# A change to a kernel

A Trainium2 kernel in Tile. Each change is traced through the code before it is run; then its result is given, and at the end why.

## The inputs

From the reference program:

~~~python
kernel_name = 'mk_adj_resnorm_d2_adj_64_36567a'
def setup_inputs(seed: int = 0):
    np.random.seed(seed)
    _w = jnp.asarray
    def _rec_inputs():
        import jax
        import jax.numpy as jnp
        _gk = jax.random.key(seed)
        x = -0.0002928 + 1 * jax.random.normal(jax.random.fold_in(_gk, 1), (8, 2048, 64), jnp.float32)
        _w = (1.0 + jnp.arange(2048, dtype=jnp.float32)) ** -0.5
        _w = _w / _w.mean()
        _pij = jnp.clip(0.00390625 * _w[:, None] * _w[None, :], 0.0, 1.0)
        _a = jax.random.uniform(jax.random.fold_in(_gk, 2), (2048, 2048)) < _pij
        _a = jnp.logical_or(_a, jnp.swapaxes(_a, -1, -2))
        _a = jnp.logical_or(_a, jnp.eye(2048, dtype=bool))
        _af = _a.astype(jnp.float32)
        _af = _af / jnp.maximum(_af.sum(-1, keepdims=True), 1.0)
        adj = _af
        return x, adj
    x, adj = _rec_inputs()
    def _L0_gnn_setup():
        import jax, jax.numpy as jnp
        import numpy as np
        key = jax.random.key(seed)
        ks = jax.random.split(key, 5)
        B, N, IN, OUT, K, D = (32, 2048, 64, 64, 3, 16)
        x = jax.random.normal(ks[0], (B, N, IN), dtype=jnp.float32)
        A = jax.random.uniform(ks[1], (N, N), dtype=jnp.float32)
        A = A / jnp.sum(A, axis=-1, keepdims=True)
        embedding = jax.random.normal(ks[2], (N, D), dtype=jnp.float32) * 0.3
        weight = jax.random.normal(ks[3], (D, K, IN, OUT), dtype=jnp.float32) * 0.1
        bias = jax.random.normal(ks[4], (D, OUT), dtype=jnp.float32) * 0.1
        return {'x': x, 'A': A, 'embedding': embedding, 'weight': weight, 'bias': bias}
    _L0_gnn_all = _L0_gnn_setup()
    _L0_gnn_in = {k: v for k, v in _L0_gnn_all.items() if k in ('embedding', 'weight', 'bias', )}
    del _L0_gnn_all
    def _L1_gnn_setup():
        import jax, jax.numpy as jnp
        import numpy as np
        CHEB_K = 3
        EMBED_DIM = 16
        DIM_IN = 64
        DIM_OUT = 64
        key = jax.random.key(seed)
        k1, k2, k3, k4, k5 = jax.random.split(key, 5)
        B, N, C, D = (32, 2048, DIM_IN, EMBED_DIM)
        x = jax.random.normal(k1, (B, N, C), dtype=jnp.float32)
        node_embeddings = jax.random.normal(k2, (N, D), dtype=jnp.float32)
        lap = jax.random.normal(k3, (N, N), dtype=jnp.float32) / jnp.sqrt(jnp.float32(N))
        weights_pool = jax.random.normal(k4, (D, CHEB_K + 1, C, DIM_OUT), dtype=jnp.float32) * 0.05
        bias_pool = jax.random.normal(k5, (D, DIM_OUT), dtype=jnp.float32) * 0.05
        return {'x': x, 'node_embeddings': node_embeddings, 'lap': lap, 'weights_pool': weights_pool, 'bias_pool': bias_pool}
    _L1_gnn_all = _L1_gnn_setup()
    _L1_gnn_in = {k: v for k, v in _L1_gnn_all.items() if k in ('node_embeddings', 'weights_pool', 'bias_pool', )}
    del _L1_gnn_all
    return {
        "x": x,
        "adj": adj,
        "L0_gnn_embedding": _L0_gnn_in["embedding"],
        "L0_gnn_weight": _L0_gnn_in["weight"],
        "L0_gnn_bias": _L0_gnn_in["bias"],
        "L1_gnn_node_embeddings": _L1_gnn_in["node_embeddings"],
        "L1_gnn_weights_pool": _L1_gnn_in["weights_pool"],
        "L1_gnn_bias_pool": _L1_gnn_in["bias_pool"],
    }
~~~

## The kernel

This version passes the check below. Parts that the changes do not touch are left out, as marked.

~~~python
from contextlib import ExitStack
from itertools import islice
import concourse.bass as bass
import concourse.tile as tile
from concourse import mybir
from concourse.masks import make_identity
from concourse._compat import with_exitstack
F32 = mybir.dt.float32
F32R = mybir.dt.float32r
AF = mybir.ActivationFunctionType
ALU = mybir.AluOpType
AX = mybir.AxisListType
P = 128
N = 2048
B = 8
C = 64
D = 16
NJ = N // P
BC = B * C
NB = 256
NBLK = N // NB
SB = NB // P
BQ = BC // P
GROUPS = NB * B // P
LN_EPS = 1e-5
V0 = C // 2
V1 = C // 4
class Pinned:
    def __init__(self, tc, engine):
        self._tc, self._engine = tc, engine
    def __getattr__(self, name):
        f = getattr(self._engine, name)
        def call(*args, **kwargs):
            return self._tc.keep_in_program_order(f(*args, **kwargs))
        return call
@with_exitstack
def two_graph_layers(ctx: ExitStack, tc: tile.TileContext, x, x_t, adj_b, adj_q, layers, out):
    nc = tc.nc
    PSUM = bass.MemoryType.PSUM
    pe, dve, act, pool = (Pinned(tc, e) for e in (nc.tensor, nc.vector, nc.scalar, nc.gpsimd))
    sp = Pinned(tc, nc.sync)
    const = ctx.enter_context(tc.tile_pool(name="const", bufs=1))
    feat = ctx.enter_context(tc.tile_pool(name="feat", bufs=1))
    stream = ctx.enter_context(tc.tile_pool(name="stream", bufs=4))
    wgt = ctx.enter_context(tc.tile_pool(name="wgt", bufs=1))
    two = ctx.enter_context(tc.tile_pool(name="two", bufs=2))
    one = ctx.enter_context(tc.tile_pool(name="one", bufs=1))
    three = ctx.enter_context(tc.tile_pool(name="three", bufs=3))
    small = ctx.enter_context(tc.tile_pool(name="small", bufs=2))
    dram = ctx.enter_context(tc.tile_pool(name="dram", bufs=1, space=bass.MemoryType.DRAM))
    ps_acc = ctx.enter_context(tc.tile_pool(name="ps_acc", bufs=2, space=PSUM))
    ps_big = ctx.enter_context(tc.tile_pool(name="ps_big", bufs=3, space=PSUM))
    def heads(t):
        return t.rearrange("p (b c) -> p b c", b=B)
    def big(name):
        return ps_big.tile([P, 2, 512], F32, tag="big", name=name)
    def copy(i, dst, src):
        if i % 2:
            act.activation(dst, src, AF.Copy)
        else:
            dve.tensor_copy(dst, src)
    x_all = feat.tile([P, NJ, BC], F32, tag="x", name="x")
    X = [x_all[:, j, :] for j in range(NJ)]
    u_all = feat.tile([P, NJ, BC], F32, tag="u", name="u")
    U = [u_all[:, j, :] for j in range(NJ)]
    def halves(a, h, lo):
        dve.tensor_copy(h, a)
        dve.tensor_tensor(lo, a, h.bitcast(F32), op=ALU.subtract)
        return h.bitcast(F32), lo.bitcast(F32)
    def units(x):
        return x.rearrange("p j x -> p (j x)").rearrange("p (v x) -> p v x", v=8)
    raw_weights, written = {}, set()
    def load_weights(li, kk, c, room=None):
        part = slice(8 * c, 8 * c + 8)
        a = room[0] if room else one.tile([P, 8, P], F32, tag="sq", name="wraw")
        act.dma_start(out=a, in_=layers[li][1][kk][:, part, :])
        third = None
        if kk == 0:
            third = room[1] if room else three.tile([P, 8, C], F32, tag="f2k", name="wthird")
            act.dma_start(out=third, in_=layers[li][2][:, part, :])
        raw_weights[li, kk, c] = a, third
    for c, slabs in enumerate((range(13), range(13, NJ), (), ())):
        for j in slabs:
            act.dma_start(out=X[j], in_=x[j * P:(j + 1) * P, :])
        load_weights(0, 0, c, (units(u_all[:, 4 + 3 * c:6 + 3 * c, :]), units(u_all[:, 6 + 3 * c:7 + 3 * c, :])))
    raw = []
    for li, (emb_t, _, _, bias) in enumerate(layers):
        e = two.tile([P, NB], F32, tag="acc", name="eraw")
        pool.dma_start(out=e, in_=emb_t.rearrange("d (c n) -> (d c) n", c=NBLK))
        b = three.tile([D, C], F32, tag="f2k", name="braw")
        pool.dma_start(out=b, in_=bias)
        raw.append((e, b))
    idle = one.tile([P, P], F32, tag="wsplit", name="idle")
    dve.memset(idle, 0.0)
    ps = big("pi")
    for _ in range(7):
        pe.matmul(ps[:, 0, 0:P], idle, idle, start=True, stop=True)
    ident = const.tile([P, P], F32, tag="ident", name="ident")
    make_identity(nc, ident)
    w_room = wgt.tile([P, NB * C], F32, tag="w", name="w")
    eps = const.tile([P, 1], F32, tag="eps", name="eps")
    nc.vector.memset(eps, LN_EPS)
    mask = const.tile([P, 4], F32, tag="mask", name="mask")
    e2 = [const.tile([P, NB], F32R, tag=f"e2{i}", name=f"e2{i}") for i in range(2)]
    e25 = const.tile([P, NB], F32R, tag="e25", name="e25")
    bst = [const.tile([P, C], F32R, tag=f"bst{i}", name=f"bst{i}") for i in range(2)]
    s1 = const.tile([P, N], F32R, tag="s1", name="s1")
    for t in (*bst, s1):
        nc.gpsimd.memset(t.bitcast(F32), 0.0)
    cst = const.tile([P, NJ], F32, tag="cst", name="cst")
    inv = const.tile([P, NJ, 2], F32, tag="inv", name="inv")
    estk = []
    for li, (e, b) in enumerate(raw):
        hl = three.tile([P, 8, P], F32R, tag="wst", name="hl")
        eh = halves(e, hl[:, 0:2, :].rearrange("p a n -> p (a n)"), hl[:, 2:4, :].rearrange("p a n -> p (a n)"))
        hb = three.tile([D, 2, C], F32R, tag="f2k", name="hb")
        bh = halves(b, hb[:, 0, :], hb[:, 1, :])
        ed = dram.tile([4 * D, N], F32, tag=f"ed{li}", name=f"ed{li}")
        for q in range(4):
            pool.dma_start(out=ed[q * D:(q + 1) * D, :].rearrange("d (c n) -> (d c) n", c=NBLK), in_=eh[q % 2])
            pool.dma_start(out=bst[li][q * D:(q + 1) * D, :].bitcast(F32), in_=bh[q // 2])
        estk.append(ed)
    dve.tensor_reduce(mask, ident.rearrange("p (q n b) -> p n q b", q=4, n=4), AX.XY, ALU.add)
    wd = {k: [dram.tile([P, 8, P], F32, tag=f"wd{k}{c}", name=f"wd{k[0]}{k[1]}{c}") for c in range(v // 8)]
          for k, v in {(0, 0): V0, (0, 1): V1, (1, 0): V0, (1, 1): V0}.items()}
    def split_weights(part, li, kk, c, room=None):
        if part == 0:
# ... lines 128 to 133 left out
            s = room() if room else one.tile([P, 8, P], F32R, tag="row", name="wsplit")
            dve.tensor_copy(s, a)
            raw_weights[li, kk, c] = a, s
            return
        a, s = raw_weights[li, kk, c]
        r = 32 if part == 1 else 96
        dve.tensor_tensor(s[r:r + 32, :, :], a[r:r + 32, :, :], s[r:r + 32, :, :].bitcast(F32), op=ALU.subtract)
        if part == 2:
            if (li, kk) == (0, 0):
                wst.ready.append(s)
            else:
                store_weights(li, kk, c)
    def store_weights(li, kk, c):
        pool.dma_start(out=wd[li, kk][c], in_=raw_weights[li, kk, c][1].bitcast(F32))
        written.add(((li, kk), c))
    bxd = {(li, j): dram.tile([NB * B, C], F32, tag=f"bx{li}{j}", name=f"bx{li}{j}")
           for li in range(2) for j in range(NBLK)}
    pd = {(li, j): dram.tile([P, GROUPS * C], F32, tag=f"pd{li}{j}", name=f"pd{li}{j}")
          for li in range(2) for j in range(NBLK)}
    x1d = [dram.tile([NB * B, C], F32, tag=f"x1d{j}", name=f"x1d{j}") for j in range(NBLK)]
    sd = [dram.tile([4, P, NJ // 2, P], F32, tag=f"sd{j}", name=f"sd{j}") for j in range(NBLK)]
    ud = [dram.tile([P, SB, BC], F32, tag=f"ud{j}", name=f"ud{j}") for j in range(NBLK)]
    zd = [dram.tile([C, NB, B], F32, tag=f"zd{j}", name=f"zd{j}") for j in range(NBLK)]
    cd = [dram.tile([2, SB, P], F32, tag=f"cd{j}", name=f"cd{j}") for j in range(NBLK)]
    def load_u(blocks):
        for j in blocks:
            sp.dma_start(out=u_all[:, 2 * j:2 * j + 2, :], in_=ud[j])
    def rows_of(t):
        return t.rearrange("(s p) o -> p s o", p=P)
    def load_s1():
        for q in range(4):
            pool.dma_start(out=s1[q * D:(q + 1) * D, :].bitcast(F32), in_=estk[1][(q // 2) * D:(q // 2 + 1) * D, :])
    plain = {("A0", 0), ("A0", 1), ("B0", 0), ("A1", 0), ("Z1", 0)}
    factors = {1: (("quarter", (0, 0)), "A11", "B11"), 2: (("quarter", (0, 1)), "A12", "B21"), 3: (("sum", 3), "A12", "B22"),
               4: (("quarter", (1, 1)), "A22", "T4"), 5: (("sum", 0), "A21", "T1"), 6: (("sum", 1), "A22", "T2"),
               7: (("sum", 2), "A11", "T3")}
    orders = {("V1", 0): (1, 2, 3, 4, 7, 6, 5), ("V1", NBLK - 1): (1, 4, 7, 6, 5, 2, 3)}
    usual = (1, 4, 7, 2, 6, 5, 3)
    class Ahead:
        def __init__(self, bufs, new, load, order, written=None):
            self.bufs, self.new, self.load, self.written = bufs, new, load, written
            self.order, self.ready, self.held = list(order), [], 0
        def fill(self):
            while (len(self.ready) + self.held < self.bufs and self.order
                   and (self.written is None or self.order[0] in self.written)):
                t = self.new()
                self.load(t, self.order.pop(0))
                self.ready.append(t)
        def next(self):
            self.fill()
            return self.ready.pop(0)
    def load_adj(t, key):
        kind, j, i = key
        src = {"plain": lambda: adj_b[j][:, 4 * i:4 * i + 4, :], "quarter": lambda: adj_q[j][i],
               "sum": lambda: sd[j][i]}[kind]()
        if key == ("plain", 0, 0):
            for m in range(4):
                sp.dma_start(out=t[:, m * NB:(m + 1) * NB], in_=src[:, m, :])
        else:
            sp.dma_start(out=t, in_=src.rearrange("p k n -> p (k n)"))
    quarters = [("quarter", at) for at in ((0, 0), (1, 1), (1, 0), (0, 1))]
    adj = Ahead(4, lambda: stream.tile([P, 4 * NB], F32, tag="a", name="a"), load_adj,
                [key for phase in ("A0", "B0", "A1") for j in range(NBLK)
                 for key in ([("plain", j, i) for i in range(NJ // 4)] if (phase, j) in plain
                             else [(kind, j, i) for kind, i in (quarters if phase == "A0" else
                                                           [factors[p][0] for p in usual])])])
    def load_last_phase():
        adj.order += [(kind, j, i) for j in range(NBLK) for kind, i in (factors[p][0] for p in orders.get(("V1", j), usual))]
        adj.fill()
    wst = Ahead(3, lambda: three.tile([P, 8, P], F32R, tag="wst", name="wst"),
                lambda t, kc: sp.dma_start(out=t.bitcast(F32), in_=wd[kc[0]][kc[1]]),
                [(k, c) for k in ((0, 0), (0, 1), (1, 0), (1, 1)) for _ in range(NBLK)
                 for c in range((V1 if k == (0, 1) else V0) // 8)], written)
    class Stage:
        def __init__(self, n, phase, j):
            self.n, self.phase, self.j = n, phase, j
            self.li, self.kk = int(phase[1]), int(phase[0] != "A")
            self.half = phase == "B0"
            self.plain = (phase, j) in plain
            self.wide = phase == "Z1" and j >= 2
            self.narrow = phase == "Z1" and j == 1
            self.length = 64 if self.plain else 56
            self.units = C // 2 if self.half else C
            self.e2 = e2[n % 2]
            self.t = self.sq = None
            self.dev = {}
        def load_e(self):
            cols = slice(self.j * NB, (self.j + 1) * NB)
            if self.narrow:
                self.e2 = e25
            for h in range(2):
                pool.dma_start(out=self.e2[64 * h:64 * h + 64, :].bitcast(F32), in_=estk[self.li][:, cols])
            if self.phase == "Z1":
                self.c = (one.tile([P, 2, NB], F32, tag="wraw", name="c") if self.j == 2
                          else two.tile([P, 2, NB], F32, tag="c", name="c"))
                pool.dma_start(out=self.c, in_=cd[self.j].rearrange("k s p -> k (s p)").partition_broadcast(P))
        def load_acc(self):
            self.acc = two.tile([P, GROUPS, C], F32, tag="acc", name="acc")
            if self.kk == 0:
                pool.dma_start(out=self.acc, in_=rows_of(bxd[self.li, self.j]))
            else:
                pool.dma_start(out=self.acc, in_=pd[self.li, self.j].rearrange("p (s o) -> p s o", o=C))
        def features(self):
            if self.t is None:
                self.t = two.tile([P, NB, B], F32, tag="t", name="t")
            return self.t
        def load_xt(self):
            t = self.features()
            pool.dma_start(out=t[0:C, :, :], in_=x_t[:, self.j * NB:(self.j + 1) * NB, :])
        def bias(self):
            ps = big("pb")
            for s in range(SB):
                pe.matmul(ps[:, s, 0:C], self.e2[:, s * P:(s + 1) * P], bst[self.li], start=True, stop=True)
            for s in range(SB):
                j = SB * self.j + s
                bx = three.tile([P, BC], F32, tag="f2k", name="bx")
                dve.tensor_tensor(heads(bx), heads(X[j]), ps[:, s, None, 0:C].to_broadcast([P, B, C]), op=ALU.add)
                rows = bxd[self.li, self.j].rearrange("(n b) o -> n b o", b=B)[s * P:(s + 1) * P]
                pool.dma_start(out=rows, in_=heads(bx))
        def weights(self, g0, g1):
            if g0 == 0:
                self.w = w_room[:, 0:NB * self.units].rearrange("p (n o) -> p n o", n=NB)
            made = []
            for g in range(g0, g1):
                if g % 4 == 0:
                    self.ws = wst.next()
                ps = big("pw").rearrange("p h (v n) -> p h v n", n=NB)
                for i in range(2):
                    for h in range(2):
                        r = slice(64 * h, 64 * h + 64)
                        pe.matmul(ps[:, h, i, :], self.ws[r, 2 * (g % 4) + i, :], self.e2[r, :],
                                  start=True, stop=True)
                made.append(ps)
            if g1 == self.units // 4:
                wst.fill()
            for g, ps in zip(range(g0, g1), made):
                dst = self.w[:, :, 4 * g:4 * g + 4].rearrange("p n (v h) -> p n v h", h=2)
                copy(0 if self.n and g % (8 if self.phase == "A0" else 3) == (2 if self.phase == "A0" else 1) else 1, dst, ps.rearrange("p h v n -> p n v h"))
        def apply(self, c):
            ps = big("po")
            s0 = 4 * c
            t = self.t.rearrange("p n b -> p (n b)")
            for s in range(4):
                for q in range(4):
                    n0 = (s0 + s) * 16 + 4 * q
                    rows, nodes = slice(n0 * B, n0 * B + 32), slice(n0, n0 + 4)
                    if self.half:
                        for h in range(2):
                            r = slice(64 * h, 64 * h + 64)
                            pe.matmul(ps[32 * q:32 * q + 32, h, s * P:(s + 1) * P], t[r, rows],
                                      self.w[r, nodes, :].rearrange("p n o -> p (n o)"), start=True, stop=True)
                    else:
                        psv = ps.rearrange("p a (s x) -> p (a s) x", s=2)
                        pe.matmul(psv[32 * q:32 * q + 32, s, :], t[:, rows],
                                  self.w[:, nodes, :].rearrange("p n o -> p (n o)"), start=True, stop=True)
            acc = self.acc[:, s0:s0 + 4, :]
            for i in range(4):
                if self.half:
                    for h in range(2):
                        dst = acc[:, :, 32 * h:32 * h + 32]
                        src = ps[:, h, :].rearrange("p (s n o) -> p s n o", s=4, n=4)[:, :, i, :]
                        dve.scalar_tensor_tensor(dst, src, mask[:, i:i + 1], dst, op0=ALU.mult, op1=ALU.add)
                else:
                    src = ps.rearrange("p a (s n o) -> p (a s) n o", s=2, n=4)[:, :, i, :]
                    dve.scalar_tensor_tensor(acc, src, mask[:, i:i + 1], acc, op0=ALU.mult, op1=ALU.add)
        def post(self, part, s0=0, s1=GROUPS):
            a = self.acc[:, s0:s1, :]
            flat = a.rearrange("p s o -> p (s o)")
            g = s1 - s0
            if self.kk == 0:
                if part == 0:
                    pool.dma_start(out=pd[self.li, self.j], in_=flat)
                return
            if part == 0:
                mean = small.tile([P, GROUPS], F32, tag="mean", name="mean")[:, 0:g]
# ... lines 309 to 311 left out
                if self.sq is None:
                    self.sq = one.tile([P, GROUPS, C], F32, tag="sq", name="sq")
                act.activation(self.sq[:, s0:s1, :].rearrange("p s o -> p (s o)"), flat, AF.Square)
            elif part == 1:
                dev = small.tile([P, GROUPS], F32, tag="dev", name="dev")[:, 0:g]
                dve.tensor_reduce(dev, self.sq[:, s0:s1, :], AX.X, ALU.add)
                act.activation(dev, dev, AF.Sqrt, bias=eps, scale=1.0 / C)
                self.dev[s0] = dev
            else:
                rstd = small.tile([P, GROUPS], F32, tag="rstd", name="rstd")[:, 0:g]
                dve.reciprocal(rstd, self.dev[s0])
                dve.tensor_tensor(a, a, rstd[:, :, None].to_broadcast([P, g, C]), op=ALU.mult)
                if self.li == 1:
                    rows = slice(self.j * NB * B + s0 * P, self.j * NB * B + s1 * P)
                    (pool if s1 - s0 == GROUPS else sp).dma_start(out=rows_of(out[rows, :]), in_=a)
                    return
                pool.dma_start(out=rows_of(x1d[self.j][s0 * P:s1 * P, :]), in_=a)
        def load_x(self, slabs):
            nodes = x1d[self.j].rearrange("(n b) o -> n (b o)", b=B)
            for s in slabs:
                pool.dma_start(out=X[SB * self.j + s], in_=nodes[s * P:(s + 1) * P, :])
        def turn(self, k, feature=None):
            slabs = X[SB * self.j:SB * self.j + SB] if feature == "x" else self.slabs
            order = list(range(SB) if feature == "x" or self.phase == "A0" else reversed(range(SB)))
            ps = big("pt")
            psv = ps.rearrange("p a (q n) -> p (a q) n", n=P)
            for s in order:
                for q in range(BQ):
                    pe.transpose(psv[:, s * BQ + q, :], slabs[s][:, q * P:(q + 1) * P], ident)
            t = self.features()
            for s in order:
                for par in range(2):
                    src = psv[64 * par:64 * par + 64, s * BQ:(s + 1) * BQ, :]
                    copy(s, t[64 * k:64 * k + 64, s * P:(s + 1) * P, par::2], src.rearrange("p q n -> p n q"))
        def product(self):
            if self.wide:
                if self.j % 2 == 0:
                    self.rest = self.pair[1].rest = self.strassen(X)
                    return islice(self.rest, self.length)
                return self.rest
            if self.narrow:
                return self.strassen(X)
            if self.phase == "Z1":
                return self.turned(X, self.softmax())
            if self.kk:
                return self.turned(U, self.loaded()) if self.plain else self.strassen(U)
            if self.n == 0 or (self.phase, self.j) == ("A0", NBLK - 1):
                self.slabs = U[SB * self.j:SB * self.j + SB]
            else:
                made = one.tile([P, SB, BC], F32, tag="wraw", name="u")
                self.slabs = [made[:, s, :] for s in range(SB)]
            return self.straight(X) if self.plain else self.strassen(X)
        def softmax(self):
            for p in range(8):
                yield [self.p[p][:, i, :] for i in range(2)]
        def loaded(self):
            for _ in range(NJ // 4):
                self.a = a = adj.next().rearrange("p (m n) -> p m n", n=NB)
                yield [a[:, i, :] for i in range(4)]
        def accumulator(self, name):
            return ps_acc.tile([P, BC], F32, tag="acc", name=name)
        def straight(self, right):
            accs = [self.accumulator("pu") for _ in range(SB)]
            for m0 in range(0, NJ, 4):
                self.a = adj.next().rearrange("p (m n) -> p m n", n=NB)
                pairs = [(s, m) for s in range(SB) for m in range(m0, m0 + 4)]
                if self.n == 0 and m0 < NJ - 4:
                    pairs.sort(key=lambda at: at[1])
                for s, m in pairs:
                    pe.matmul(accs[s], self.a[:, m - m0, s * P:(s + 1) * P], right[m],
                              start=(m == 0), stop=(m == NJ - 1))
                    yield 2
                    if m == NJ - 1:
                        copy(s if self.n else 1, self.slabs[s], accs[s])
            self.store_u()
        def store_u(self):
            if self.kk == 0 and self.slabs[0] is not U[-SB]:
                for s in range(SB):
                    (sp if self.li else pool).dma_start(out=ud[self.j][:, s, :], in_=self.slabs[s])
        def strassen(self, right):
            half = BC // 2
            k_slab = NJ // 2
            sums = self.sums
            rights = {"B11": lambda k: right[2 * k][:, 0:half], "B21": lambda k: right[2 * k + 1][:, 0:half],
                      "B22": lambda k: right[2 * k + 1][:, half:BC]}
            for i in range(4):
                rights[f"T{i + 1}"] = lambda k, i=i: sums[i](k)
            order = orders.get((self.phase, self.j), usual)
            if self.wide:
                temps = [three.tile([P, BC], F32, tag="f2k", name="temp") for _ in range(3)]
                mine = {f"A{h + 1}{t + 1}": self.pair[h].quarters[t] for h in range(2) for t in range(2)}
            else:
                room = one.tile([P, 4, half], F32, tag="wsplit", name="temps")
                temps = [room[:, i, :] for i in range(4)]
                mine = {f"A{h + 1}{t + 1}": self.halves[h, t] for h in range(2) for t in range(2)} if self.narrow else {}
            nodes = NB if self.wide else P
            streamed = self.phase == "A0"
            inside = streamed or self.wide or self.narrow
            def quarter(name):
                if streamed:
                    mine[name] = adj.next()
                    adj.held += 1
            def sum_of_a(i, name, a, b, op):
                dve.tensor_tensor(mine[name], mine[a], mine[b], op=op)
                if streamed:
                    pool.dma_start(out=sd[self.j][i].rearrange("p k n -> p (k n)"), in_=mine[name])
            def times(p):
                _, left, what = factors[p]
                acc = self.accumulator(f"p{p}")[:, 0:2 * nodes]
                a = (mine[left] if inside else adj.next()).rearrange("p (k n) -> p k n", n=nodes)
                for k in range(k_slab):
                    start, stop = k == 0, k == k_slab - 1
                    if self.kk:
                        for q in range(2):
                            pe.matmul(acc[:, q * nodes:(q + 1) * nodes], rights[what](k)[:, q * P:(q + 1) * P],
                                      a[:, k, :], start=(start and q == 0), stop=(stop and q == 1))
                            yield nodes / NB
                    else:
                        pe.matmul(acc, a[:, k, :], rights[what](k), start=start, stop=stop)
                        yield 1
                return acc
            def add(dst, a, b, op=ALU.add):
                if not isinstance(dst, tuple):
                    dve.tensor_tensor(dst, a, b, op=op)
# ... lines 436 to 496 left out
        def used(self, what):
            first = {"T4": 0, "T1": 4, "T2": 8, "T3": 12}.get(what)
            if (self.phase, self.j) in (("A0", NBLK - 1), ("Z1", NBLK - 2)) and first is not None:
                load_u(range(first // 2, min(first // 2 + 2, NBLK - 1 + self.li)))
        def repeat(self, s):
            if self.wide:
                self.pair[s].store_z()
            if self.narrow and s == 0:
                self.store_z()
            if self.half:
                t = self.t[:, s * P:(s + 1) * P, :]
                if self.j == NBLK - 1:
                    act.copy(t[64:128, :, :], t[0:64, :, :])
                else:
                    pool.dma_start(out=t[64:128, :, :], in_=t[0:64, :, :])
        def turned(self, stationary, moving):
            accs = [self.accumulator("pz").rearrange("p (q n) -> p q n", n=NB) for _ in range(2)]
            m0 = 0
# ... lines 515 to 527 left out
            for s in range(SB):
                self.repeat(s)
        def turned_half(self, i, acc):
            t = self.features()
            for par in range(2):
                r = slice(64 * par, 64 * par + 64)
                src = acc[r, :, :].rearrange("p q n -> p n q")
                at = slice(par + 4 * i, par + 4 * i + 3, 2)
                if self.phase == "Z1":
                    dve.tensor_tensor(t[64:128, :, at], src, self.c[r, 1, :, None].to_broadcast([64, NB, 2]),
                                      op=ALU.mult)
                else:
                    copy(par, t[0:64, :, at], src)
        def store_z(self):
            pool.dma_start(out=zd[self.j], in_=self.t[64:128, :, :])
        def load_z(self):
            pool.dma_start(out=self.features()[64:128, :, :], in_=zd[self.j])
        def sums_of_a(self, c):
            q = self.a.rearrange("p (k t) (s n) -> p t s k n", t=2, s=2)
            r = one.tile([P, 4, 2, P], F32, tag="sq", name="sums")
            dve.tensor_tensor(r[:, 0], q[:, 0, 1], q[:, 1, 1], op=ALU.add)
            dve.tensor_tensor(r[:, 1], r[:, 0], q[:, 0, 0], op=ALU.subtract)
            dve.tensor_tensor(r[:, 2], q[:, 0, 0], q[:, 0, 1], op=ALU.subtract)
            dve.tensor_tensor(r[:, 3], q[:, 1, 0], r[:, 1], op=ALU.subtract)
            sp.dma_start(out=sd[self.j][:, :, 2 * c:2 * c + 2, :].rearrange("i p k n -> p i k n"), in_=r)
        def scores(self, c):
            ps = big("ps")
            for i in range(2):
                m = 2 * c + i
                pe.matmul(ps[:, 0, i * NB:(i + 1) * NB], s1[:, m * P:(m + 1) * P], self.e2,
                          start=True, stop=True)
            p = three.tile([P, 2, NB], F32, tag="f2k", name="p")
            dve.scalar_tensor_tensor(p, ps[:, 0, :].rearrange("p (m n) -> p m n", m=2), 0.0,
                                     self.c[:, 0, None, :].to_broadcast([P, 2, NB]),
                                     op0=ALU.max, op1=ALU.subtract)
            act.activation(p.rearrange("p m n -> p (m n)"), p.rearrange("p m n -> p (m n)"), AF.Exp)
            self.p[c] = p
# ... lines 565 to 582 left out
        def take_halves(self):
            self.halves = {(h, t): stream.tile([P, 4 * NB], F32, tag="a", name="p") for h in range(2) for t in range(2)}
        def normalize(self, t):
            if self.narrow:
                for h in range(2):
                    p = self.halves[h, t].rearrange("p (m n) -> p m n", n=P)
                    dve.tensor_tensor(p, p, self.c[:, 1, None, h * P:h * P + P].to_broadcast([P, NJ // 2, P]),
                                      op=ALU.mult)
                return
            p = self.quarters[t].rearrange("p (m n) -> p m n", n=NB)
            dve.tensor_tensor(p, p, self.c[:, 1, None, :].to_broadcast([P, NJ // 2, NB]), op=ALU.mult)
        def scores_of_rows(self, s, h):
            ps = big("pr")
            for i in range(2):
                at = (2 * h + i) * 512
                pe.matmul(ps[:, i, :], self.e2[:, s * P:(s + 1) * P], s1[:, at:at + 512],
                          start=True, stop=True)
            if h == 0:
                self.top = small.tile([P, 2], F32, tag="top", name="top")
                self.r = [one.tile([P, 1024], F32, tag=tag, name=tag) for tag in ("sq", "row")]
            dve.tensor_scalar(self.r[h], ps.rearrange("p a x -> p (a x)"), 0.0, 0.0, op0=ALU.max, op1=ALU.max,
                              accum_out=self.top[:, h:h + 1])
        def statistics(self, s):
            j = SB * self.j + s
            dve.tensor_tensor(cst[:, j:j + 1], self.top[:, 0:1], self.top[:, 1:2], op=ALU.max)
            low = small.tile([P, 1], F32, tag="low", name="low")
            dve.tensor_scalar(low, cst[:, j:j + 1], -1.0, None, op0=ALU.mult)
            for h, r in enumerate(self.r):
                act.activation(r, r, AF.Exp, bias=low, accum_out=inv[:, j, h:h + 1])
        def store_c(self):
            mine = slice(SB * self.j, SB * self.j + SB)
            dve.tensor_tensor(inv[:, mine, 0], inv[:, mine, 0], inv[:, mine, 1], op=ALU.add)
            dve.reciprocal(inv[:, mine, 0], inv[:, mine, 0])
            for k, a in enumerate((cst, inv[:, :, 0])):
                pool.dma_start(out=cd[self.j][k].rearrange("s p -> p s"), in_=a[:, mine])
    HB = BC // 2
    class Sums:
        def __init__(self, slabs, rooms):
            q = slabs.rearrange("p (k t) (c x) -> p t c k x", t=2, c=2)
            self.b11, self.b12, self.b21, self.b22 = q[:, 0, 0], q[:, 0, 1], q[:, 1, 0], q[:, 1, 1]
            self.t = [self.b12 if r is None else r for r in rooms]
        def make(self, i, k0=0, k1=NJ // 2):
            cut = lambda a: a[:, k0:k1, :]
            t, b11, b12, b21, b22 = ([cut(a) for a in self.t], *map(cut, (self.b11, self.b12, self.b21, self.b22)))
            if i == 0:
                dve.tensor_tensor(t[0], b12, b11, op=ALU.subtract)
            elif i == 1:
                dve.tensor_tensor(t[1], b22, t[0], op=ALU.subtract)
            elif i == 2:
                dve.tensor_tensor(t[2], b22, b12, op=ALU.subtract)
            else:
                dve.tensor_tensor(t[3], b22, t[0], op=ALU.subtract)
                dve.tensor_tensor(t[3], t[3], b21, op=ALU.subtract)
        def __getitem__(self, i):
            return lambda k: self.t[i][:, k, :]
    def thirds(a, n):
        return [a[:, i * 2048:(i + 1) * 2048].rearrange("p (k x) -> p k x", x=HB) for i in range(n)]
    flat_x, flat_u = (a.rearrange("p j x -> p (j x)") for a in (x_all, u_all))
    sums = {}
    for phase, slabs, room, n in (("B0", u_all, w_room[:, 10240:16384], 3), ("A1", x_all, flat_u, 4),
                                  ("V1", u_all, flat_x, 3)):
        r = thirds(room, n)
        sums[phase] = Sums(slabs, [r[1], r[2], r[3], r[0]] if n == 4 else [r[0], None, r[1], r[2]])
    sums["A0"] = sums["Z1"] = sums["A1"]
    stages = [Stage(8 * i + j, phase, j) for i, phase in enumerate(("A0", "B0", "A1", "Z1", "V1"))
              for j in range(NBLK)]
    for st in stages:
        st.sums = sums.get(st.phase)
# ... lines 651 to 656 left out
    split_rooms = [lambda: one.tile([P, 8, P], F32R, tag="wsplit", name="wsplit"),
                   lambda: one.tile([P, 8, P], F32R, tag="wraw", name="wsplit"),
                   lambda: one.tile([P, 8, P], F32R, tag="row", name="wsplit"),
                   lambda: two.tile([P, 8, P], F32R, tag="acc", name="wsplit")]
    wst.order = wst.order[4:]
    plans = [{} for _ in stages]
    def put(n, i, f, *args):
        plans[n].setdefault(i * stages[n].length / 64, []).append((f, args))
    def spread(n, first, last, jobs):
        for i, job in enumerate(jobs):
            put(n, first + (last - first) * i / max(len(jobs) - 1, 1), *job)
    for c, (n, places) in enumerate(((0, (40, 42, 44)), (0, (50, 52, 54)), (0, (58, 60, 62)), (1, (2, 4, 6)))):
        for part, place in enumerate(places):
            put(n, place, split_weights, part, 0, 0, c, split_rooms[c])
    for c in range(V0 // 8):
        put(1, 8 + 6 * c, store_weights, 0, 0, c)
    put(4, 48, load_s1)
    later = [(0, 1, c) for c in range(V1 // 8)] + [(1, 0, c) for c in range(V0 // 8)]
    for n, key in enumerate(later):
        put(2 + n, 4, load_weights, *key)
        for part in range(3):
            put(2 + n, 24 + 5 * part, split_weights, part, *key)
    for c in range(V0 // 8):
        put(26 + c, 10, load_weights, 1, 1, c)
        for part in range(3):
            put(26 + c, 40 + part, split_weights, part, 1, 1, c)
    for i, (n, place) in ((0, (8, 51)), (3, (8, 54)), (2, (9, 1)), (1, (9, 10))):
        put(n, place, sums["B0"].make, i)
    for i, place in enumerate((16, 24, 30, 52)):
        put(1, place, sums["A0"].make, i)
    for i, place in ((0, 20), (3, 24), (2, 32)):
        put(16, place, sums["A1"].make, i, 0, 7)
        put(16, 50, sums["A1"].make, i, 7, 8)
    put(17, 10, sums["A1"].make, 1)
    for i, place in ((0, 2), (3, 6), (2, 16), (1, 26)):
        put(32, place, sums["V1"].make, i)
    for n, st in enumerate(stages):
        phase = st.phase
        cuts = (0, 3, 6, 9, 12, 14, 16) if st.units == C else (0, 3, 6, 8)
        if phase == "V1" and st.j:
            put(n, 4, st.weights, 0, 1)
            cuts = (1, 4, 7, 10, 13, 16)
        weights = [(st.weights, *g) for g in zip(cuts, cuts[1:])]
        bursts = None
        if phase == "A0":
            for c in range(NJ // 4 if st.j == 1 else 0):
                put(n, 16 * c + 10, st.sums_of_a, c)
            spread(n + 1, 1, 31, weights)
            turned, bursts, posts = 33, (38, 38, 38, 38), (50,)
        elif phase == "B0":
            for c in range(NJ // 4 if st.j == 0 else 0):
                put(n, (10, 26, 36, 57)[c], st.sums_of_a, c)
            if st.j == 7:
                spread(n, 35, 54, weights)
                bursts, posts = (0, 0, 6, 10), ()
                put(n + 1, 16, st.load_x, range(SB))
                for k in range(6):
                    put(n + 1, (11 if k < 3 else 12.5) + 0.5 * k, st.post, k % 3, 8 - k // 3 * 8, 16 - k // 3 * 8)
            else:
                spread(n + 1, 3, 13, weights)
                bursts, posts = (19, 19, 29, 29), (38, 46.5, 50)
                put(n + 2, 5, st.load_x, range(SB))
        elif phase == "A1":
            spread(n + 1, 12, 34.5, weights)
            turned, bursts, posts = 4, (43, 43, 43, 43), (56,)
            for s, h, place in ((0, 0, 38), (0, 1, 40), (1, 0, 57), (1, 1, 60)):
                put(*((n, place) if st.j or s == 0 else (n + 1, place - 43)), st.scores_of_rows, s, h)
            put(n, 41, st.statistics, 0)
            put(*((n, 62) if st.j else (n + 1, 19)), st.statistics, 1)
            put(n + 1, 24, st.store_c)
        elif phase == "V1":
            spread(n, (22 if 0 < st.j < 7 else 12 if st.j else 4), (62 if st.j < 7 else 42), weights)
            bursts, posts = (4, 4, 4, 4), (15, 19, 23)
            put(n, 20, st.load_z)
        if bursts and n + 1 < len(stages):
            if phase[0] == "A":
                put(n + 1, turned, st.turn, 1)
            for i, place in enumerate(bursts):
                put(n + 1, place, st.apply, i if phase == "A0" else i ^ 2)
            for k, place in enumerate(posts):
                put(n + 1, place, st.post, k)
        if n + 1 < len(stages):
            if n < 24 or n > 30:
                put(n, 44 if n < 23 else 37 if n < 24 else 4, stages[n + 1].load_e)
        if phase[0] == "A":
            put(n, 48 if n == 0 else 36 if st.li == 0 else 38.5, st.bias)
            if st.li == 0:
                put(max(n, 1), 20 if n else 4, st.load_xt)
            else:
                put(n, 47 if st.j else 57, st.turn, 0, "x")
        if phase != "Z1":
            put(*((1, 26) if n == 0 else (n, 54) if st.kk == 0 else (n, 30)), st.load_acc)
        elif st.narrow:
            put(24, 1, st.take_halves)
            put(23, 48, st.load_e)
            for t, places in enumerate(((3, 5, 37), (7, 10, 40))):
                for i, place in enumerate(places):
                    put(24, place, *((st.numerators, t, i) if i < 2 else (st.normalize, t)))
            put(26, 10, load_last_phase)
        elif st.wide:
            first, even, odd = (n - 2, (16, 24, 32), (40, 48, 56)) if n % 2 == 0 else (n - 2, (28, 36, 44), (4, 12, 20))
            load = ((25, 40) if n == 28 else (n - 3, 4)) if n % 2 == 0 else (n - 3, 10)
            if n == 26:
                first, even, odd, load = 25, (4, 12, 18), (22, 30, 36), (24, 40)
            elif n == 27:
                first, even, odd, load = 25, (66, 69, 72), (44, 52, 58), (25, 8)
            put(*load, st.load_e)
            for t, places in enumerate((even, odd)):
                for i, place in enumerate(places):
                    at = (first, place) if place < 64 else (first + 1, place - 64)
                    put(*at, *((st.numerators, t, i) if i < 2 else (st.normalize, t)))
        else:
            st.p = [None] * 8
# ... lines 770 to 775 left out
    for c in (2, 3):
        put(len(stages) - 1, 50, last.apply, c)
    put(len(stages) - 1, 58, last.post, 0, 8, 16)
    for n, st in enumerate(stages):
        done = 0
        todo = sorted(plans[n])
        def catch_up():
            while todo and todo[0] <= done:
                for f, args in plans[n][todo.pop(0)]:
                    f(*args)
        catch_up()
# ... lines 787 to 795 left out
    last.apply(1)
    for part, g0, g1 in ((0, 4, 8), (1, 0, 4), (2, 0, 4), (1, 4, 8), (2, 4, 8)):
        last.post(part, g0, g1)
def kernel(x, adj, L0_gnn_embedding, L0_gnn_weight, L0_gnn_bias,
           L1_gnn_node_embeddings, L1_gnn_weights_pool, L1_gnn_bias_pool):
# ... lines 801 to 803 left out
    def laid(a, shape, order, flat):
        return np.ascontiguousarray(np.asarray(a).reshape(shape).transpose(order)).reshape(flat)
    def four_times(a):
        return np.ascontiguousarray(np.repeat(a[:, None], 4, axis=1)).reshape(P, *a.shape[2:])
    arrays = {
        "x": laid(x, (B, N, C), (1, 0, 2), (N, BC)),
        "x_t": laid(x, (B, N, C), (2, 1, 0), (C, N, B)),
        "adj_q": laid(adj, (NBLK, SB, P, NJ // 2, 2, P), (0, 1, 4, 5, 3, 2), (NBLK, SB, 2, P, NJ // 2, P)),
# ... lines 812 to 826 left out
    ap = {name: nc.dram_tensor(f"in_{name}", a.shape, mybir.dt.from_np(a.dtype), kind="ExternalInput").ap()
          for name, a in arrays.items()}
    out = nc.dram_tensor("out", (N * B, C), F32, kind="ExternalOutput").ap()
# ... lines 830 to 836 left out
~~~

## The check

Each version is built for the chip and then run in the instruction-level simulator with its race detector on. The run must end, and the outputs must be finite and agree with the reference within bounds. A version can fail by a data race, a semaphore race, a deadlock, NaN or inf, wrong values, a read of memory that it has not written, or a refusal by the build. The simulator fills memory that was never written with NaN and refuses most reads of bytes that still belong to an earlier tile. Tile gives a tile its slot at its first write; tiles of one tag take their slots in the order in which the code first writes them, while other ready work may be reordered; a deadlock over slots is found when the kernel is built.

## Change 1, to the kernel above

~~~diff
--- before.py
+++ after.py
@@ -48,8 +48,12 @@
     three = ctx.enter_context(tc.tile_pool(name="three", bufs=3))
     small = ctx.enter_context(tc.tile_pool(name="small", bufs=2))
     dram = ctx.enter_context(tc.tile_pool(name="dram", bufs=1, space=bass.MemoryType.DRAM))
-    ps_acc = ctx.enter_context(tc.tile_pool(name="ps_acc", bufs=2, space=PSUM))
+    ps_acc = ctx.enter_context(tc.tile_pool(name="ps_acc", bufs=1, space=PSUM))
     ps_big = ctx.enter_context(tc.tile_pool(name="ps_big", bufs=3, space=PSUM))
+    in_use = [0]
+    in_turn = mybir.DependencyInfo(mybir.DependencyClass.Sync, mybir.DependencyReason.DATA)
+    def acc_bank(i):
+        return ps_acc.tile([P, BC], F32, tag=f"acc{in_use[0] ^ i}", name="pa")
     def heads(t):
         return t.rearrange("p (b c) -> p b c", b=B)
     def big(name):
@@ -179,8 +183,9 @@
                 t = self.new()
                 self.load(t, self.order.pop(0))
                 self.ready.append(t)
-        def next(self):
-            self.fill()
+        def next(self, fill=True):
+            if fill or not self.ready:
+                self.fill()
             return self.ready.pop(0)
     def load_adj(t, key):
         kind, j, i = key
@@ -250,25 +255,37 @@
                 dve.tensor_tensor(heads(bx), heads(X[j]), ps[:, s, None, 0:C].to_broadcast([P, B, C]), op=ALU.add)
                 rows = bxd[self.li, self.j].rearrange("(n b) o -> n b o", b=B)[s * P:(s + 1) * P]
                 pool.dma_start(out=rows, in_=heads(bx))
-        def weights(self, g0, g1):
-            if g0 == 0:
+        def weights(self, v0, v1):
+            if v0 == 0:
                 self.w = w_room[:, 0:NB * self.units].rearrange("p (n o) -> p n o", n=NB)
-            made = []
-            for g in range(g0, g1):
-                if g % 4 == 0:
-                    self.ws = wst.next()
-                ps = big("pw").rearrange("p h (v n) -> p h v n", n=NB)
-                for i in range(2):
-                    for h in range(2):
-                        r = slice(64 * h, 64 * h + 64)
-                        pe.matmul(ps[:, h, i, :], self.ws[r, 2 * (g % 4) + i, :], self.e2[r, :],
-                                  start=True, stop=True)
-                made.append(ps)
-            if g1 == self.units // 4:
-                wst.fill()
-            for g, ps in zip(range(g0, g1), made):
-                dst = self.w[:, :, 4 * g:4 * g + 4].rearrange("p n (v h) -> p n v h", h=2)
-                copy(0 if self.n and g % (8 if self.phase == "A0" else 3) == (2 if self.phase == "A0" else 1) else 1, dst, ps.rearrange("p h v n -> p n v h"))
+                self.ws = {}
+            for c in range(v0 // 8, (v1 - 1) // 8 + 1):
+                if c not in self.ws:
+                    self.ws[c] = wst.next(fill=False)
+            pairs = list(range(v0, v1))
+            made = [(v, big("pw").rearrange("p h (v n) -> p h v n", n=NB)) for v in pairs[:-1:2]]
+            spare = []
+            if len(pairs) % 2:
+                spare = [pairs.pop()]
+                made.append((spare[0], acc_bank(1).rearrange("p (h v n) -> p h v n", h=2, n=NB)))
+            for at in zip(spare + pairs, pairs + spare):
+                for h, v in enumerate(at):
+                    r = slice(64 * h, 64 * h + 64)
+                    i, ps = (v - v0) % 2, made[(v - v0) // 2][1]
+                    ins = pe.matmul(ps[:, h, i, :], self.ws[v // 8][r, v % 8, :], self.e2[r, :], start=True, stop=True)
+                    if v in spare and h == 0:
+                        first = ins
+                    elif v in spare:
+                        tc.add_manual_dep(ins.ins, first.ins.name, in_turn, reason="one bank, two row tiles")
+            wst.held = 1 if v1 % 8 else 0
+            wst.fill()
+            if spare:
+                made.insert(1, made.pop())
+            for k, (v, ps) in enumerate(made):
+                m = 1 if v in spare else 2
+                dst = self.w[:, :, 2 * v:2 * v + 2 * m].rearrange("p n (v h) -> p n v h", h=2)
+                on_dve = k == len(made) // 2 and v not in spare and self.n and (v > 16 if self.phase == "A0" else self.phase != "V1" or v0)
+                copy(0 if on_dve else 1, dst, ps.rearrange("p h v n -> p n v h"))
         def apply(self, c):
             ps = big("po")
             s0 = 4 * c
@@ -369,7 +386,8 @@
                 self.a = a = adj.next().rearrange("p (m n) -> p m n", n=NB)
                 yield [a[:, i, :] for i in range(4)]
         def accumulator(self, name):
-            return ps_acc.tile([P, BC], F32, tag="acc", name=name)
+            in_use[0] ^= 1
+            return acc_bank(0)
         def straight(self, right):
             accs = [self.accumulator("pu") for _ in range(SB)]
             for m0 in range(0, NJ, 4):
@@ -692,17 +710,22 @@
         put(32, place, sums["V1"].make, i)
     for n, st in enumerate(stages):
         phase = st.phase
-        cuts = (0, 3, 6, 9, 12, 14, 16) if st.units == C else (0, 3, 6, 8)
-        if phase == "V1" and st.j:
-            put(n, 4, st.weights, 0, 1)
-            cuts = (1, 4, 7, 10, 13, 16)
+        sevens = phase == "V1" or n in (*range(1, 7), *range(16, 23))
+        cuts = (0, 6, 12, 16) if st.half else (0, 4, 11, 18, 25, 32) if sevens else (0, 6, 12, 18, 24, 28, 32)
         weights = [(st.weights, *g) for g in zip(cuts, cuts[1:])]
+        def place_weights(n, places):
+            for place, job in zip(places, weights):
+                put(n, place, *job)
         bursts = None
         if phase == "A0":
             for c in range(NJ // 4 if st.j == 1 else 0):
                 put(n, 16 * c + 10, st.sums_of_a, c)
-            spread(n + 1, 1, 31, weights)
-            turned, bursts, posts = 33, (38, 38, 38, 38), (50,)
+            if sevens:
+                place_weights(n + 1, (1, 5, 14, 23, 32))
+                turned, bursts, posts = 34.5, (39.5, 39.5, 39.5, 39.5), (51,)
+            else:
+                spread(n + 1, 1, 31, weights)
+                turned, bursts, posts = 33, (38, 38, 38, 38), (50,)
         elif phase == "B0":
             for c in range(NJ // 4 if st.j == 0 else 0):
                 put(n, (10, 26, 36, 57)[c], st.sums_of_a, c)
@@ -717,7 +740,10 @@
                 bursts, posts = (19, 19, 29, 29), (38, 46.5, 50)
                 put(n + 2, 5, st.load_x, range(SB))
         elif phase == "A1":
-            spread(n + 1, 12, 34.5, weights)
+            if sevens:
+                place_weights(n + 1, (1, 6, 14, 23.2, 32.3))
+            else:
+                spread(n + 1, 12, 34.5, weights)
             turned, bursts, posts = 4, (43, 43, 43, 43), (56,)
             for s, h, place in ((0, 0, 38), (0, 1, 40), (1, 0, 57), (1, 1, 60)):
                 put(*((n, place) if st.j or s == 0 else (n + 1, place - 43)), st.scores_of_rows, s, h)
@@ -725,7 +751,7 @@
             put(*((n, 62) if st.j else (n + 1, 19)), st.statistics, 1)
             put(n + 1, 24, st.store_c)
         elif phase == "V1":
-            spread(n, (22 if 0 < st.j < 7 else 12 if st.j else 4), (62 if st.j < 7 else 42), weights)
+            place_weights(n, (4, *((14, 23.2, 32.3, 41.5) if st.j in (0, 7) else (23.2, 32.3, 41.5, 50.7))))
             bursts, posts = (4, 4, 4, 4), (15, 19, 23)
             put(n, 20, st.load_z)
         if bursts and n + 1 < len(stages):
@@ -749,7 +775,7 @@
         elif st.narrow:
             put(24, 1, st.take_halves)
             put(23, 48, st.load_e)
-            for t, places in enumerate(((3, 5, 37), (7, 10, 40))):
+            for t, places in enumerate(((3, 7, 22), (37, 39.5, 57))):
                 for i, place in enumerate(places):
                     put(24, place, *((st.numerators, t, i) if i < 2 else (st.normalize, t)))
             put(26, 10, load_last_phase)
~~~

### Trace

1. The hunks.
- `ps_acc` goes to bufs=1 with tags `acc0`, `acc1`, each [P, 512] fp32, one bank. New names: `in_use`, `in_turn`, `acc_bank`.
- `Ahead.next` gains `fill`; tag `wst`, 3 slots.
- `weights` is indexed by v (0..31, or 0..15 in B0); an odd count puts its last v in `acc_bank(1)`; touches `big`, `wst.held`, `self.ws`, `self.w`.
- `accumulator` flips `in_use` and takes `acc_bank(0)`.
- New `cuts`, `place_weights`, new places for A0, A1 and V1.
- The places of `numerators` and `normalize` for the narrow stage move.

2. PSUM space. Two tags of one bank plus `big` at 3 × 2 banks make 8 banks, as before. Accumulators alternate acc1, acc0, acc1, which is the old two-slot rotation.

3. Shapes and indices. For n=1, cuts (0,4,11,18,25,32). Call (4,11): `pairs[:-1:2]` of 4..10 is 4, 6, 8, so three `big` tiles; `spare=[10]`; `made[3]` is the spare. The zip gives (10,4), (4,5), (5,6), ..., (9,10): h=0 covers 10,4..9 and h=1 covers 4..9,10, so every (v, h) is written once. For v=10, `i = 0` and `made[6 // 2]`; the spare view has v = 512/(2·256) = 1, so `ps[:, h, 0, :]` is legal. The `dst` columns are 2v..2v+2m: 8..12, 12..16, 16..20, 20..22, and the next call starts at 22. The last call (25,32) ends at 2·31+2 = 64 = `units`. The old mapping had weight index 8c + 2(g%4) + i = 2g + i = v at columns 4g.., which agrees. Even calls, (0,4), (0,6), (28,32), give 2, 3, 2 tiles and no spare. B0 ends at 2·16 = 32 = `C // 2`.

4. Two row tiles in one bank? The spare's h=0 (partitions 0-63) and h=1 (64-127) both write one bank. The Trainium skill, "PSUM — Partial Sum Buffer", states that different row tiles writing one bank and quadrant at once collide. `first` is set on the first zip trip, and the h=1 matmul on the last trip gets `tc.add_manual_dep(ins.ins, first.ins.name, in_turn, ...)` of class Sync, which orders them. Both use `start=True`: the second clears bits only, and nothing accumulates afterwards. In `big` tiles h selects the bank, so each bank has one row tile.

5. Can `big` deadlock? Each call takes at most three tiles for three slots; their copies follow in the same call and earlier `big` users were read earlier in program order. The copies are issued after all matmuls, and none waits on a later PE instruction.

6. Slots of `wst`. Stage 0, cuts (0,6,12,18,24,28,32), with w0, w1, w2 ready from the splits and w3 split at stage 1, places 2, 4, 6.
- (0,6): pops w0, held=1, ready 2, no load.
- (6,12): pops w1; w3 was appended. Ready w2, w3.
- (12,18): pops w2; ready 1 + held 1 < 3, so a load follows if the key is in `written`; its slot is one whose readers are already issued.
- (24,28) pops w3, held=1; (28,32) sets held=0 and fills to three.
Sevens: (0,4) pops c0; (4,11) pops c1, c0 is finished, `fill` loads one after the matmuls; (11,18), (18,25) likewise; (25,32) needs only c3, held=0. After each call live tiles are ready + held ≤ 3, and `fill=False` keeps a load from claiming a slot before c's last matmuls. When `written` blocks the fill, an empty `ready` calls `fill` again at the pop; the keys are stored stages earlier (`store_weights` at 26..29 for V1 at 32). B0 (0,6,12,16) pops 2 tiles, matching `V1 // 8`.

7. Does the spare take a bank still in use? `acc_bank(1)` is the bank not taken by the latest `accumulator`. Spares are made while stage n+1 (n in 1..6, 16..22) or V1 stage n runs. `plain` holds A0 0 and 1, B0 0, A1 0 and Z1 0, so stages 2..7, 17..23 and 32..39 all run `strassen`, which opens one accumulator per `times`; `straight` and `turned`, with two open, are stages 0, 1, 8, 16, 24 and get no spare. The danger is a previous product still unread: its reader would come after the spare's write, and the one slot would never free.

8. Places in steps, `place * 56 / 64`; each product is 8 steps (8 yields of 1, or 16 of P/NB = 0.5).
- A0: 5, 14, 23, 32 give 4.4, 12.25, 20.1, 28: products 1, 2, 3, 4 of `usual`, that is p1, p4, p7, p2.
- A1: 6, 14, 23.2, 32.3 give 5.25, 12.25, 20.3, 28.3: the same products.
- V1, j in 1..6: 20.3, 28.3, 36.3, 44.4: during p7, p2, p6, p5, previous banks p4, p7, p2, p6.
- V1, j in (0, 7): 12.25 to 36.3, products 2 to 5 of the special orders.
Every spare falls four to five steps inside a product, so the current accumulator is open in the other bank. Whether any previous product is held past that point is decided in the left-out part of `strassen` and `add`. The printed lines show four `temps` for partial sums and no held accumulator. Stage 2 follows stage 1, whose `straight` copies both accumulators inside its loop.

9. The next product after a spare takes the spare's tag; its matmul waits for the spare's copy, which `made.insert(1, made.pop())` issues early, on ACT since `v not in spare` fails. That copy needs only PE work issued before it.

10. Overwriting `w_room`. V1: `put(n, 4, ...)` for the previous stage's `apply` is entered in the plan in iteration n-1, before `weights(0,4)` at the same key, so the reads precede the write. A0 and A1 applies at 39.5 and 43 follow the last weights at 32 and 32.3; `turn` at 34.5 in A0 and at 4 in A1 precedes them; `load_acc` ran in stage n. At A1 place 1, `w_room` was last read by the apply at 43 of the prior stage, or, in stage 17, by the apply at 10 of stage 16. B0's sums use columns from 10240 and are last read in stage 15; the first full-width write is in stage 17. `e2[n % 2]` is reloaded at place 44 (37 for n=23), after 32.3; in V1, stage n+1 loads the other buffer. Stage 39 finishes at 41.5, before `apply` at 50. Stage 32: `self.e2` comes from `load_e` in stage 31.

11. The narrow stage. For t=0 the order is numerators 3, 7, normalize 22; for t=1 it is 37, 39.5, 57; all in stage 24, before stage 25 reads `halves`. `take_halves` at 1 precedes them and `self.c` loads in stage 23. `numerators` is left out; its `f2k` or `big` use against the `scores` of stage 24 cannot be traced.

12. Weighing. No printed line yields a certain fault. Possible ones, by order met: a build deadlock on `acc0`/`acc1` if a product stays unread past mid-product (step 8), then the bank shared by two row tiles. The latter is the riskiest new access, and the Sync `add_manual_dep` line closes it. The forecast is a pass.

Verdict before the run: it passes the check (chance of passing: 72 in 100).

### Result

The version failed with a data race.

~~~text
PsumBankConflict: PSUM bank conflict (core 0): PE WRITE(pa_682) and the earlier PE WRITE(pa_682) both use PSUM bank 1, partitions 0-31, and nothing orders them: the earlier instruction is PE instruction #225 and engine PE is only synchronized with PE instructions through #220. PSUM collision: two Tensor Engine matmuls from different row tiles (stationary operands at SBUF partitions 0 and 64, tiling mode 64x128) write the same PSUM bank quadrant (partitions 0-127 and 0-127) without ordering. The PE array runs different row tiles of one tiling mode concurrently; on trn2 this is NRT error 1004 (PSUM_COLLISION) at 4 or more fp32 columns per matmul and silently wrong sums at 1-2 columns.
Prior Instruction I-683 :  PE Matmult wait:S[Activation_49]>=21 out=[dt.float32@pa_682_set:[[512, 128], [1, 256]]] in=[dt.float32r@e21_141_set:[[256, 64], [1, 256]], dt.float32r@wst_455_set+256:[[1024, 64], [1, 128]]] start_tensor_calc=True stop_tensor_calc=True tile_size=(64, 128) tile_position=(0, 0) 
Current Instruction I-696 :  PE Matmult out=[dt.float32@pa_682_set+256:[[512, 128], [1, 256]]] in=[dt.float32r@e21_141_set+16384:[[256, 64], [1, 256]], dt.float32r@wst_455_set+65792:[[1024, 64], [1, 128]]] start_tensor_calc=True stop_tensor_calc=True tile_size=(64, 128) tile_position=(64, 0)  update:S[PE_49]+=5
~~~

## Trying a fix

The message names one call, `weights(4, 11)` of stage 1: `e21` is `e2[1]`, and `wst_455_set+256` is 2·128, so v % 8 = 2, v = 10. The prior I-683 is the spare's h=0 matmul, first of 14; the current I-696, thirteen later, is h=1, the last. They write columns 0-255 and 256-511 of `pa_682`, from row tiles 0 and 64. Step 4 took the `add_manual_dep` line to order them, but I-696 carries no wait: the edge between two PE instructions left only queue order, and PE was synchronized through #220, short of #225. Putting both halves in one bank set it off. Seven pairs need seven banks, an odd number, so sharing stays; a round trip through ACT can separate the halves. The other printed `big` uses keep row tiles in separate banks.

~~~diff
--- before.py
+++ after.py
@@ -52,5 +52,4 @@
     ps_big = ctx.enter_context(tc.tile_pool(name="ps_big", bufs=3, space=PSUM))
     in_use = [0]
-    in_turn = mybir.DependencyInfo(mybir.DependencyClass.Sync, mybir.DependencyReason.DATA)
     def acc_bank(i):
         return ps_acc.tile([P, BC], F32, tag=f"acc{in_use[0] ^ i}", name="pa")
@@ -268,22 +267,17 @@
             if len(pairs) % 2:
                 spare = [pairs.pop()]
-                made.append((spare[0], acc_bank(1).rearrange("p (h v n) -> p h v n", h=2, n=NB)))
             for at in zip(spare + pairs, pairs + spare):
                 for h, v in enumerate(at):
                     r = slice(64 * h, 64 * h + 64)
-                    i, ps = (v - v0) % 2, made[(v - v0) // 2][1]
-                    ins = pe.matmul(ps[:, h, i, :], self.ws[v // 8][r, v % 8, :], self.e2[r, :], start=True, stop=True)
-                    if v in spare and h == 0:
-                        first = ins
-                    elif v in spare:
-                        tc.add_manual_dep(ins.ins, first.ins.name, in_turn, reason="one bank, two row tiles")
+                    i = (v - v0) % 2
+                    ps = acc_bank(1).rearrange("p (h v n) -> p h v n", h=2, n=NB) if v in spare else made[(v - v0) // 2][1]
+                    pe.matmul(ps[:, h, i, :], self.ws[v // 8][r, v % 8, :], self.e2[r, :], start=True, stop=True)
+                    if v in spare:
+                        act.activation(self.w[:, :, 2 * v + h], ps[:, h, i, :], AF.Copy)
             wst.held = 1 if v1 % 8 else 0
             wst.fill()
-            if spare:
-                made.insert(1, made.pop())
             for k, (v, ps) in enumerate(made):
-                m = 1 if v in spare else 2
-                dst = self.w[:, :, 2 * v:2 * v + 2 * m].rearrange("p n (v h) -> p n v h", h=2)
-                on_dve = k == len(made) // 2 and v not in spare and self.n and (v > 16 if self.phase == "A0" else self.phase != "V1" or v0)
+                dst = self.w[:, :, 2 * v:2 * v + 4].rearrange("p n (v h) -> p n v h", h=2)
+                on_dve = k == len(made) // 2 and self.n and (v > 16 if self.phase == "A0" else self.phase != "V1" or v0)
                 copy(0 if on_dve else 1, dst, ps.rearrange("p h v n -> p n v h"))
         def apply(self, c):
~~~

Each half of the spare is now its own tile of one tag with one slot. The h=1 matmul must wait for the ACT copy of h=0, and that copy waits for the h=0 matmul, so a semaphore chain orders the two row tiles. The copy is issued before the h=1 matmul, so no cycle arises; columns 2v and 2v+1 match the old layout, and PSUM stays at eight banks. A later fault hidden by this one is the main risk. Chance of passing: 82 in 100.

The patched version passed the check.

The run confirms that an ACT copy between the spare's two halves, with one tile per half, orders the two row tiles; the patched version was not run on a chip. It cures the fault and keeps the seven-wide cuts. It makes the call's last matmul wait for ACT's copy of the spare's first half, and turns the spare's one copy into two. No other printed place needs mending.

## Why change 1 failed

The Trainium skill, "PSUM — Partial Sum Buffer", gives the rule: different row tiles must not write one bank and quadrant at once, and software must synchronise them. Order of issue on the Tensor engine is not that synchronisation, so the second write needs a wait on the first one's completion.

Before the change, h selected the bank in each `big` tile, so each bank had one row tile. That protected these matmuls.

An actual overlap at 256 columns would raise error 1004 on a chip. Whether twelve matmuls in between prevent it was not run.

The trace in hindsight. Step 4 found the pair and closed it wrongly: the h=1 matmul gets an `add_manual_dep` "of class Sync, which orders them". It assumed without checking that an edge between two instructions of one engine becomes a wait on completion. Both `ins` and `first` come from `pe.matmul`, and `Pinned` already keeps them in program order, so the edge added nothing beyond queue order. No printed instruction of another engine reads the spare's bank between the two writes. Step 12 repeated the error with "the Sync `add_manual_dep` line closes it".

The other suspicion, a deadlock on `acc0`/`acc1`, did not occur: the failing version was built and ran, and the patched version passes with `acc_bank` and `accumulator` unchanged. The indices of step 3 and the places listed in step 8 recount correctly. Step 8's "four to five steps inside a product" does not fit the first spare of A1, which falls at 5.25; that is still inside its product.

To carry over. When a change lets matmuls from different row tiles of one tiling mode (here with operands at partitions 0 and 64) write one quadrant of one PSUM bank, check that a wait on the first one's completion, such as a chain through another engine, or an explicit drain lies between them. A manual dependency from one PE instruction to another gave no such wait here.
